# A change to a kernel

A Trainium2 kernel in raw Bass. Each change is traced through the code before it is run; then its result is given, and at the end why.

## The inputs

From the reference program:

~~~python
kernel_name = 'mk_xattn_ffn_d1_seqx_r4_7472c3'
~~~

The reference program's inputs, by name, type and shape:

~~~text
x: float32 [64, 128, 512]
ctx_2048: float32 [64, 128, 512]
L0_xattn_Wq: float32 [512, 2048]
L0_xattn_Wk: float32 [512, 512]
L0_xattn_Wv: float32 [512, 512]
L0_xattn_Wo: float32 [2048, 512]
L0_xattn_q_norm_w: float32 [128]
L0_xattn_k_norm_w: float32 [128]
L0_ffn_gate_w: float32 [12, 512]
L0_ffn_w1: float32 [12, 64, 512]
L0_ffn_w2: float32 [12, 512, 64]
L0_ffn_w3: float32 [12, 64, 512]
~~~

## The kernel

This version passes the check below. Parts that the changes do not touch are left out, as marked.

~~~python
from contextlib import ExitStack
import numpy as np
import concourse.bass as bass
from concourse import mybir
from concourse.alu_op_type import AluOpType as ALU
NB, SEQ, HID = 64, 128, 512
NH, NG, HD = 16, 4, 128
HPG = NH // NG
NC = HID // 128
NU = NB * NG
T = NB * SEQ
E, F = 12, 64
CAP = -(-T * 5 // (4 * E))
NT = -(-CAP // 128)
CP = NT * 128
STRIDE = 2 * CP
LIST1 = E * STRIDE
SPARE = LIST1 + E * CP
BIG = 1 << 20
ATTN_EPS, LN_EPS = 1e-6, 1e-5
def experts(nc, gt, w13, w2T, out):
    f32, i32 = mybir.dt.float32, mybir.dt.int32
    ACT = mybir.ActivationFunctionType
# ... lines 24 to 65 stand in the diff
        to_i = [sb(f"to_{i}", [128, NT, 2], i32) for i in range(2)]
        xg = [sb(f"xg_{i}", [128, NT, HID]) for i in range(2)]
# ... lines 68 to 109 stand in the diff
                wait_apart(pool, (d_from[i], 16 * j + 16), (xg_used[i], j))
                for t in range(NT):
                    nc.gpsimd.indirect_dma_start(
                        out=xg[i][:, t, :], out_offset=None, in_=xn2_d,
                        in_offset=bass.IndirectOffsetOnAxis(ap=from_i[i][:, t, 0:1], axis=0),
                        bounds_check=T - 1, oob_is_err=False).then_inc(d_g[i], 16)
            def scatter_add(j, i):
                e = 2 * j + i
                wait_apart(pool, (d_to[i], 16 * j + 16), (d_add[1 - i], 16 * NT * (j + i)))
                for t in range(NT):
                    wait_apart(pool, (yev_done[t % 2], CNT[t % 2] * e + t // 2 + 1))
                    nc.gpsimd.indirect_dma_start(
                        out=out, out_offset=bass.IndirectOffsetOnAxis(ap=to_i[i][:, t, 0:1], axis=0),
                        in_=yb[i][:, t, :], in_offset=None, compute_op=ALU.add).then_inc(d_add[i], 16)
# ... lines 124 to 142 stand in the diff
        def _(pe):
            def transposes(j, i):
# ... lines 145 to 186 stand in the diff
                step(j, 0)
# ... lines 188 to 222 stand in the diff
                step(j, 0)
                step(j, 1)
            step(PAIRS - 1, 0)
# ... lines 226 to 248 stand in the diff
                step(j, 0)
                step(j, 1)
            step(PAIRS - 1, 0)
            step(PAIRS - 1, 1, more=False)
def build(nc, x, xT, cT, wq, wk, wv, wo, qw, kw, gateT, w13, w2T, out):
    f32, f32r, bf16, i32, u32 = (mybir.dt.float32, mybir.dt.float32r, mybir.dt.bfloat16,
                                 mybir.dt.int32, mybir.dt.uint32)
    ACT = mybir.ActivationFunctionType
    AX = mybir.AxisListType
    xn2_d = nc.dram_tensor("xn2_scratch", (T, HID), f32, kind="Internal").ap()
    table_d = nc.dram_tensor("token_table", (SPARE + CP, 2), i32, kind="Internal").ap()
    def wait(eng, sem, n, apart=False):
        if isinstance(n, int) and n <= 0:
            return
        if apart:
            wait_apart(eng, (sem, n))
        else:
            eng.wait_ge(sem, n)
    def wait_apart(eng, *pairs):
        with ExitStack() as regs:
            values = []
            for s, n in pairs:
                if not isinstance(n, int):
                    reg = regs.enter_context(eng.register(f"wait_{s.name}_{nc.next_id()}"))
                    eng.reg_add(reg, n, 0)
                    n = reg
                values.append((s, n))
            eng.wait_ge(s_const, 1)
            for s, n in values:
                if not (isinstance(n, int) and n <= 0):
                    eng.wait_ge(s, n)
    keep = ExitStack()
    with keep:
        def sem(name):
            return keep.enter_context(nc.semaphore(name))
        def psum(name):
            return keep.enter_context(nc.psum_tensor(name, [128, 512], f32))
        ident = keep.enter_context(nc.sbuf_tensor("ident", [128, 128], f32))
        ones_b = keep.enter_context(nc.sbuf_tensor("ones_b", [128, 128], bf16))
        macc = keep.enter_context(nc.sbuf_tensor("macc", [128, 2 * E], bf16))
        pb = [psum(f"pb{i}") for i in range(8)]
        s_table, s_const = sem("s_table_scattered"), sem("s_const")
        with ExitStack() as ctx:
            def sb(name, shape, dt=f32):
                return ctx.enter_context(nc.sbuf_tensor(name, shape, dt))
            wqp = [sb(f"wq_{p}", [128, NC, NH * HD], f32r) for p in ("hi", "lo")]
            wkvp = [sb(f"wkv_{p}", [128, 2, NC, NG * HD], f32r) for p in ("hi", "lo")]
            wop = [sb(f"wo_{p}", [128, NH, HID], f32r) for p in ("hi", "lo")]
            xp = [sb(f"x_{p}", [128, NC, 128], f32r) for p in ("hi", "lo")]
            cp = [sb(f"c_{p}", [128, NC, 128], f32r) for p in ("hi", "lo")]
            qp = [sb(f"q_{p}", [128, HPG, 128], f32r) for p in ("hi", "lo")]
            kp = [sb(f"k_{p}", [128, NG, 128], f32r) for p in ("hi", "lo")]
            vp = [sb(f"v_{p}", [128, NG, HD], f32r) for p in ("hi", "lo")]
            ptp = [sb(f"pt_{p}", [128, HPG, 128], f32r) for p in ("hi", "lo")]
            otp = [sb(f"ot_{p}", [128, HPG, 128], f32r) for p in ("hi", "lo")]
# ... lines 304 to 333 left out
            Q_B, K_B, V_B, S_B, PT_B, QT_B, OT_B, WO_B = pb
            d_w = [sem("d_w_even"), sem("d_w_odd")]
# ... lines 336 to 338 left out
            df_done, e10_done, den_done, w0_done, w1_done = (sem(n) for n in (
# ... lines 340 to 362 left out
            block = ctx.enter_context(nc.Block())
# ... lines 364 to 378 left out
            def _(sp):
                sp.dma_start(gate[:, :, :], gateT).then_inc(d_small, 16)
                sp.dma_start(qw_s, qw).then_inc(d_small, 16)
                sp.dma_start(kw_s, kw).then_inc(d_small, 16)
                for l, (kind, n) in enumerate(LOTS):
                    if l >= 2:
                        sp.wait_ge(w_lo, l - 1)
# ... lines 386 to 391 left out
                    sp.dma_start(stage(l), src).then_inc(d_w[l % 2], 16)
                sp.wait_ge(s_const, 1)
                sp.dma_start(table_d[LIST1:, :].rearrange("(e p t) o -> p e (t o)", p=128, t=NT),
                             sentinel[:, :, :].rearrange("p t o -> p (t o)")[:, None, :].broadcast_to(
                                 [128, E + 1, 2 * NT])).then_inc(d_sent, 16)
                sp.dma_start(out[T:T + CP, :], x.rearrange("b t n -> (b t) n")[0:CP, :]).then_inc(d_sent, 16)
                sp.wait_ge(w_lo, NLOT)
                raw_v = raw.rearrange("p (c t) -> p c t", c=NC)
                def load_c(b):
                    wait(sp, x_lo, b)
                    sp.dma_start(raw_v, cT[b]).then_inc(d_c, 16)
                def load_x(b):
                    wait(sp, c_lo, b + 1)
                    sp.dma_start(raw_v, xT[b]).then_inc(d_x, 16)
                def load_stat(b):
                    wait(sp, bx_done, b)
                    sp.dma_start(x_stat, x[b]).then_inc(d_xs, 16)
                def load_res(b):
                    wait_apart(sp, (xn2_done, b), (d_x1, 16 * b))
                    sp.dma_start(x_res, x[b]).then_inc(d_xr, 16)
                def store_x1(b):
                    wait(sp, x1_done, b + 1)
                    sp.dma_start(out[bass.ds(b * 128, 128), :], x_res).then_inc(d_x1, 16)
                def store_xn2(b):
                    wait_apart(sp, (xn2_done, b + 1))
                    sp.dma_start(xn2_d[bass.ds(b * 128, 128), :], xn2).then_inc(d_xn2, 16)
# ... lines 418 to 439 left out
                sp.wait_ge(d_x1, 16 * NB)
                sp.wait_ge(d_xn2, 16 * NB)
                sp.wait_ge(d_sent, 32)
            @block.tensor
            def _(pe):
                pe.wait_ge(s_mw, 1)
                for n in range(4):
                    l = QLOT + n
                    pe.wait_ge(d_w[l % 2], 16 * (l // 2 + 1))
# ... lines 449 to 452 left out
                PARTS = ((0, 0), (0, 1), (1, 0))
                def project(bank, lhs, rhs):
                    n = 0
                    for c in range(NC):
                        for a, b_ in PARTS:
                            mm = nc.tensor.matmul(bank[:, :], lhs[a][:, c, :], rhs[b_][:, c, :],
# ... lines 459 to 474 left out
                def transpose_q(b, g):
# ... lines 476 to 478 left out
                    for h in range(HPG):
                        tr = nc.tensor.transpose(QT_B[:, h * 128:(h + 1) * 128],
                                                 q_nat[:, h * 128:(h + 1) * 128], ident[:, :])
                    tr.then_inc(q_tr, 1)
                def transpose_k(b):
                    wait(pe, k_sc, b + 1)
                    for g in range(NG):
                        tr = nc.tensor.transpose(K_B[:, g * 128:(g + 1) * 128],
                                                 k_nat[:, g * 128:(g + 1) * 128], ident[:, :])
                    tr.then_inc(k_tr, 1)
                def scores(b, g):
# ... lines 490 to 494 left out
                    for h in range(HPG):
                        for n, (a, b_) in enumerate(PARTS):
                            mm = nc.tensor.matmul(S_B[:, h * 128:(h + 1) * 128], qp[a][:, h, :],
                                                  kp[b_][:, g, :], start=(n == 0), stop=(n == 2))
                    mm.then_inc(sc_done, 1)
                def transpose_p(b, g):
# ... lines 501 to 503 left out
                    for h in range(HPG):
                        tr = nc.tensor.transpose(PT_B[:, h * 128:(h + 1) * 128],
                                                 probs[:, h * 128:(h + 1) * 128], ident[:, :])
                    tr.then_inc(pt_done, 1)
                def attend(b, g):
                    u = 4 * b + g
                    wait(pe, v_lo, b + 1)
                    wait(pe, pt_lo, u + 1)
                    wait(pe, ot_lo, u)
                    if g == 3:
                        wait(pe, pos_read_count, b)
                    for n, (a, b_) in enumerate(PARTS):
# ... lines 516 to 533 stand in the diff
                    wait(pe, k_lo, b + 2)
                    for c in range(NC):
                        tr = nc.tensor.transpose(K_B[:, c * 128:(c + 1) * 128],
                                                 xn2[:, c * 128:(c + 1) * 128], ident[:, :])
                    tr.then_inc(xt_done, 1)
                def route(b):
                    wait(pe, xt_cp, b + 1)
                    for c in range(NC):
                        mm = nc.tensor.matmul(K_B[:, 0:E], xn2T[:, c * 128:(c + 1) * 128], gate[:, c, :],
                                              start=(c == 0), stop=(c == NC - 1))
                    mm.then_inc(lg_done, 1)
                def positions(b):
# ... lines 546 to 548 left out
                    nc.tensor.matmul(OT_B[:, 0:2 * E], tri[:, :], mask, start=True, stop=False)
                    nc.tensor.matmul(OT_B[:, 0:2 * E], ones_b[:, :], macc[:, :],
# ... lines 551 to 560 left out
                def body(b, first=False, last=False):
                    for g in range(NG):
                        has_prev = not (first and g == 0)
                        has_next = not (last and g == NG - 1)
                        prev = (b, g - 1) if g else (b - 1, NG - 1)
                        nxt = (b, g + 1) if g < NG - 1 else (b + 1, 0)
                        scores(b, g)
                        if has_prev:
                            attend(*prev)
                        if g == 3 and not last:
                            keys(b + 1)
                            values(b + 1)
                        if has_next:
                            queries(*nxt)
                        if g == 2 and not first:
# ... lines 576 to 600 stand in the diff
                                             xn2[:, c * 128:(c + 1) * 128], ident[:, :])
                tr.then_inc(xt_done, 1)
                route(NB - 1)
                pe.wait_ge(mk, NB)
                pe.wait_ge(mac, NB)
                pe.wait_ge(ot_lo, NU)
                nc.tensor.matmul(OT_B[:, 0:2 * E], tri[:, :], mask, start=True, stop=False)
                nc.tensor.matmul(OT_B[:, 0:2 * E], ones_b[:, :], macc[:, :],
                                 start=False, stop=True).then_inc(pos_done, 1)
            @block.scalar
            def _(act):
                for l, (kind, n) in enumerate(LOTS):
                    if kind == "q":
                        act.wait_ge(w_cent, l - QLOT + 1)
                    else:
                        act.wait_ge(d_w[l % 2], 16 * (l // 2 + 1))
                    nc.scalar.copy(lot_parts(l)[0], stage(l)).then_inc(w_hi, 1)
                raw_v = raw.rearrange("p (c t) -> p c t", c=NC)
                def split_c(b):
                    wait(act, d_c, 16 * (b + 1))
                    wait(act, v_done, b)
                    nc.scalar.copy(cp[0][:, :, :], raw_v).then_inc(c_hi, 1)
                def split_x(b):
                    wait(act, d_x, 16 * (b + 1))
                    wait(act, q_done, 4 * b)
                    nc.scalar.copy(xp[0][:, :, :], raw_v).then_inc(x_hi, 1)
                def copy_k(b):
# ... lines 628 to 630 left out
                    nc.scalar.copy(k_nat, K_B[:, :]).then_inc(k_cp, 1)
                def split_k(b):
                    wait(act, k_tr, b + 1)
                    wait(act, sc_done, 4 * b)
                    if isinstance(b, int) and b == 0:
                        act.wait_ge(wqk_done, 1)
                    nc.scalar.activation(kp[0][:, :, :], K_B[:, :].rearrange("p (g t) -> p g t", g=NG),
                                         ACT.Copy, scale=wqk).then_inc(k_hi, 1)
                def split_v(b):
                    wait(act, v_done, b + 1)
                    wait(act, ot_done, 4 * b)
                    nc.scalar.copy(vp[0][:, :, :], V_B[:, :].rearrange("p (g t) -> p g t", g=NG)).then_inc(v_hi, 1)
                def copy_q(b, g):
# ... lines 644 to 647 left out
                    nc.scalar.copy(q_nat, Q_B[:, :]).then_inc(q_cp, 1)
                def split_q(b, g):
# ... lines 650 to 652 left out
                    nc.scalar.copy(qp[0][:, :, :], QT_B[:, :].rearrange("p (h t) -> p h t", h=HPG)).then_inc(q_hi, 1)
# ... lines 654 to 662 left out
                def split_p(b, g):
# ... lines 664 to 666 left out
                    nc.scalar.copy(ptp[0][:, :, :], PT_B[:, :].rearrange("p (h t) -> p h t", h=HPG)).then_inc(pt_hi, 1)
                def split_o(b, g):
# ... lines 669 to 671 left out
                    nc.scalar.copy(otp[0][:, :, :], OT_B[:, :].rearrange("p (h t) -> p h t", h=HPG)).then_inc(ot_hi, 1)
# ... lines 673 to 676 left out
                def copy_xt(b, keys_after=True):
# ... lines 678 to 680 left out
                    nc.scalar.copy(xn2T, K_B[:, :]).then_inc(xt_cp, 1)
                act.wait_ge(w_lo, NLOT)
                split_c(0)
                split_x(0)
                copy_k(0)
                copy_q(0, 0)
                split_k(0)
                split_q(0, 0)
                def body(b, first=False, last=False):
                    for g in range(NG):
                        prev = (b, g - 1) if g else (b - 1, NG - 1)
                        nxt = (b, g + 1) if g < NG - 1 else (b + 1, 0)
                        if not (first and g == 0):
                            split_o(*prev)
# ... lines 695 to 702 stand in the diff
                        if not (last and g == NG - 1):
                            copy_q(*nxt)
                        if g == 2 and not first:
# ... lines 706 to 716 stand in the diff
                    body(b)
                body(NB - 1, last=True)
                split_o(NB - 1, NG - 1)
                copy_xt(NB - 1, keys_after=False)
                exp_diff(NB - 1)
            @block.vector
            def _(dve):
                def minus(part, whole):
                    return nc.vector.tensor_tensor(part[1], whole, part[0].bitcast(f32), ALU.subtract)
                nc.vector.memset(mean_w[:, :], 1.0 / HID).then_inc(s_mw, 1)
                nc.vector.memset(neghalf, -0.5)
                nc.vector.memset(macc[:, :], 0.0)
                nc.vector.memset(list_off[:, 0:1], 0.0)
                nc.vector.memset(list_off[:, 1:2], float(LIST1)).then_inc(mac, 1)
                dve.wait_ge(d_small, 48)
                nc.vector.tensor_tensor(wqk, qw_s, kw_s, ALU.mult).then_inc(wqk_done, 1)
                for l, (kind, n) in enumerate(LOTS):
                    if kind == "q":
                        dve.wait_ge(w_mean, n + 1)
                        nc.vector.tensor_tensor(stage(l), stage(l),
                                                pb[n][:, None, :].broadcast_to([128, NC, 512]),
                                                ALU.subtract).then_inc(w_cent, 1)
                    dve.wait_ge(w_hi, l + 1)
                    hi, lo = lot_parts(l)
                    nc.vector.tensor_tensor(lo, stage(l), hi.bitcast(f32), ALU.subtract).then_inc(w_lo, 1)
                raw_v = raw.rearrange("p (c t) -> p c t", c=NC)
# ... lines 743 to 746 left out
                def split_c(b):
                    wait(dve, c_hi, b + 1)
                    minus(all3(cp), raw_v).then_inc(c_lo, 1)
# ... lines 750 to 759 left out
                def square_k(b):
                    wait(dve, k_cp, b + 1)
                    wait(dve, k_m, b)
                    wait(dve, q_sq, 4 * b)
                    for g in range(NG):
                        kk = k_nat[:, g * 128:(g + 1) * 128]
                        sq = nc.vector.tensor_tensor_reduce(out=junk[:, g, :], in0=kk, in1=kk, scale=1.0, scalar=0.0,
                                                            op0=ALU.mult, op1=ALU.add, accum_out=k_ssq[:, g:g + 1])
                    sq.then_inc(k_sq, 1)
                def scale_k(b):
                    wait(dve, k_r, b + 1)
                    kv = k_nat.rearrange("p (g t) -> p g t", g=NG)
                    nc.vector.tensor_tensor(kv, kv, k_rms[:, :, None].broadcast_to([128, NG, 128]),
                                            ALU.mult).then_inc(k_sc, 1)
                def split_k(b):
                    wait(dve, k_hi, b + 1)
                    nc.vector.scalar_tensor_tensor(out=kp[1][:, :, :], in0=view(K_B), scalar=wqk,
                                                   in1=kp[0][:, :, :].bitcast(f32), op0=ALU.mult,
                                                   op1=ALU.subtract).then_inc(k_lo, 1)
# ... lines 779 to 816 left out
                def split_o(b, g):
                    wait(dve, ot_hi, 4 * b + g + 1)
                    minus(all3(otp), view(OT_B)).then_inc(ot_lo, 1)
                def residual(b):
                    wait(dve, wo_used, 4 * b + 4)
                    wait(dve, d_xr, 16 * (b + 1))
                    nc.vector.tensor_tensor(x_res, x_res, WO_B[:, :], ALU.add).then_inc(x1_done, 1)
                def stats_2(b):
                    wait(dve, x1_done, b + 1)
                    nc.vector.bn_stats(bn_2, x_res).then_inc(b2_done, 1)
                    wait(dve, b2_done, b + 1, apart=True)
                    wait(dve, ve2_done, b)
                    wait(dve, xn2_done, b)
                    nc.vector.bn_aggr(mv_2, bn_2).then_inc(mv2_done, 1)
# ... lines 831 to 836 left out
                def copy_logits(b):
                    wait(dve, lg_done, b + 1)
                    nc.vector.tensor_copy(lg, K_B[:, 0:E]).then_inc(lg_cp, 1)
# ... lines 840 to 853 left out
                def place(b):
                    wait(dve, pos_done, b + 1)
                    nc.vector.tensor_tensor(posm, OT_B[:, 0:2 * E], mask, ALU.mult).then_inc(pm, 1)
                    wait(dve, mac, b + 1)
                    nc.vector.tensor_tensor(macc[:, :], macc[:, :], mask, ALU.add).then_inc(mac, 1)
                    wait(dve, e10_done, b + 1)
                    nc.vector.tensor_scalar(den, e10, 1.0, None, ALU.add).then_inc(den_done, 1)
# ... lines 861 to 863 left out
                    wait(dve, den_done, b + 1)
# ... lines 865 to 867 left out
                    nc.vector.tensor_scalar(over, pos2, float(CAP), float(BIG), ALU.is_ge, ALU.mult).then_inc(ov, 1)
# ... lines 869 to 874 left out
                    nc.vector.tensor_copy(entry_t[:, :, 0], tokf.broadcast_to([128, 2])).then_inc(tok_i, 1)
# ... lines 876 to 885 left out
                split_c(0)
                split_x(0)
                stats_x(0)
                square_k(0)
                square_q(0, 0)
                scale_k(0)
                split_k(0)
                split_q(0, 0)
                def body(b, first=False, last=False):
                    for g in range(NG):
                        prev = (b, g - 1) if g else (b - 1, NG - 1)
                        nxt = (b, g + 1) if g < NG - 1 else (b + 1, 0)
                        if g == 1 and not first:
                            residual(b - 1)
                        if g == 3 and not first:
                            copy_logits(b - 1)
                        maxima(b, g)
                        if not (first and g == 0):
                            split_o(*prev)
                        if g == 0:
                            split_v(b)
                        if g == 2 and not first:
                            norm2(b - 1)
# ... lines 909 to 931 stand in the diff
                body(1)
                with dve.Fori(2, NB - 1) as b:
                    body(b)
                body(NB - 1, last=True)
                split_o(NB - 1, NG - 1)
                residual(NB - 1)
                stats_2(NB - 1)
                norm2(NB - 1)
                copy_logits(NB - 1)
                choose(NB - 1)
                place(NB - 1)
            @block.gpsimd
            def _(pool):
                nc.gpsimd.memset(ident[:, :], 0.0)
                nc.gpsimd.memset(ones_b[:, :], 1.0)
                nc.gpsimd.memset(tri[:, :], 1.0)
                nc.gpsimd.iota(iota12[:, :], pattern=[[1, E]], base=0, channel_multiplier=0,
# ... lines 949 to 952 left out
                nc.gpsimd.iota(sentinel[:, :, 0], pattern=[[1, NT]], base=T,
                               channel_multiplier=NT).then_inc(s_zero, 1)
# ... lines 955 to 963 left out
                def rms_k(b):
                    wait(pool, k_sq, b + 1, apart=True)
                    nc.gpsimd.tensor_scalar(k_ms, k_ssq, 1.0 / HD, ATTN_EPS, ALU.mult, ALU.add).then_inc(k_m, 1)
                    wait(pool, k_m, b + 1)
                    wait(pool, k_sc, b)
                    nc.gpsimd.tensor_tensor(k_rms, k_ms, neghalf, ALU.pow).then_inc(k_r, 1)
                def rms_q(b, g):
                    u = 4 * b + g
                    wait(pool, q_sq, u + 1)
                    if g == 0:
                        wait(pool, eps_done, b + 1)
                    nc.gpsimd.tensor_tensor(q_ms, q_ssq, eps_x.broadcast_to([128, HPG]), ALU.add).then_inc(q_m, 1)
                    wait(pool, q_m, u + 1)
                    wait(pool, exp_done, u)
                    nc.gpsimd.tensor_tensor(q_rms, q_ms, neghalf, ALU.pow).then_inc(q_r, 1)
# ... lines 979 to 984 left out
                def scatter(b):
                    wait_apart(pool, (dst_rdy, b + 1), (w1_done, b + 1))
                    for k in range(2):
                        nc.gpsimd.indirect_dma_start(
                            out=table_d, out_offset=bass.IndirectOffsetOnAxis(ap=dst[:, k:k + 1], axis=0),
                            in_=entry_t[:, k, :], in_offset=None, bounds_check=SPARE - 1,
                            oob_is_err=False).then_inc(s_table, 16)
                pool.wait_ge(mac, 1)
                pool.wait_ge(d_sent, 32)
                eps_of_x(0)
                rms_k(0)
                rms_q(0, 0)
                def body(b, first=False, last=False):
# ... lines 998 to 1009 stand in the diff
                body(1)
                with pool.Fori(2, NB - 1) as b:
                    body(b)
                body(NB - 1, last=True)
                rstd2(NB - 1)
                scatter(NB - 1)
                pool.wait_ge(s_table, 32 * NB)
        experts(nc, gt=dict(wait=wait, wait_apart=wait_apart, sem=sem, pb=pb, ident=ident, ones_b=ones_b,
                            macc=macc, xn2_d=xn2_d, table_d=table_d), w13=w13, w2T=w2T, out=out)
    return nc
def kernel(x, ctx_2048, L0_xattn_Wq, L0_xattn_Wk, L0_xattn_Wv, L0_xattn_Wo, L0_xattn_q_norm_w,
# ... lines 1021 to 1023 left out
    def by_width(a):
        a = np.asarray(a)
        return np.ascontiguousarray(a.reshape(NB, SEQ, NC, 128).transpose(0, 3, 2, 1))
    def pieces(a):
        return np.ascontiguousarray(a.reshape(NC, 128, -1).transpose(1, 0, 2))
    w1, w2, w3 = (np.asarray(a) for a in (L0_ffn_w1, L0_ffn_w2, L0_ffn_w3))
    w13 = np.concatenate([w1, w3], axis=1).transpose(0, 2, 1)
    w13 = np.ascontiguousarray(w13.reshape(E, NC, 128, 2 * F).transpose(0, 2, 1, 3))
    arrays = {
# ... lines 1033 to 1036 left out
        "gateT": pieces(np.asarray(L0_ffn_gate_w).T), "w13": w13,
        "w2T": np.ascontiguousarray(w2.transpose(0, 2, 1)),
# ... lines 1039 to 1046 left out
~~~

## The check

Each version is built for the chip and then run in the instruction-level simulator with its race detector on. The run must end, and the outputs must be finite and agree with the reference within bounds. A version can fail by a data race, a semaphore race, a deadlock, NaN or inf, wrong values, a read of memory that it has not written, or a refusal by the build. The simulator fills memory that was never written with NaN and refuses most reads of bytes that still belong to an earlier tile.

## Change 1, to the kernel above

~~~diff
--- before.py
+++ after.py
@@ -24,42 +24,9 @@
     wait, wait_apart, sem, pb, ident, ones_b, macc, xn2_d, table_d = (gt[k] for k in (
         "wait", "wait_apart", "sem", "pb", "ident", "ones_b", "macc", "xn2_d", "table_d"))
     with ExitStack() as ctx:
-        tot = ctx.enter_context(nc.sbuf_tensor("tot", [128, E], f32))
-        first_n = ctx.enter_context(nc.sbuf_tensor("first_n", [128, E], i32))
-        s_tot, s_min, s_n = sem("totals_done"), sem("totals_clipped"), sem("first_n_done")
-        d_join = [sem("d_joined_even"), sem("d_joined_odd")]
-        d_tail = sem("d_tail")
-        block = ctx.enter_context(nc.Block())
-        @block.tensor
-        def _(pe):
-            nc.tensor.matmul(pb[0][:, 0:2 * E], ones_b[:, :], macc[:, :], start=True, stop=True).then_inc(s_tot, 1)
-        @block.vector
-        def _(dve):
-            dve.wait_ge(s_tot, 1)
-            nc.vector.tensor_scalar(tot[:, :], pb[0][:, 0:E], float(CAP), None, ALU.min).then_inc(s_min, 1)
-            dve.wait_ge(s_min, 1)
-            nc.vector.tensor_copy(first_n[:, :], tot[:, :]).then_inc(s_n, 1)
-        def join(eng, p):
-            eng.wait_ge(s_n, 1)
-            for e in range(p, E, 2):
-                n = eng.value_load(first_n[0:1, e:e + 1], min_val=0, max_val=CAP)
-                eng.dma_start(table_d[bass.ds(n + e * STRIDE, CP), :],
-                              table_d[LIST1 + e * CP:LIST1 + (e + 1) * CP, :]).then_inc(d_join[p], 16)
-        @block.scalar
-        def _(act):
-            join(act, 1)
-        @block.sync
-        def _(sp):
-            join(sp, 0)
-            for p in range(2):
-                sp.wait_ge(d_join[p], 16 * (E // 2))
-            sp.dma_start(table_d[0:E * STRIDE, :].rearrange("(e s) o -> e s o", e=E)[:, CAP:CP, :],
-                         table_d[SPARE + CAP:SPARE + CP, :][None, :, :].broadcast_to([E, CP - CAP, 2])
-                         ).then_inc(d_tail, 16)
-            sp.wait_ge(d_tail, 16)
-    with ExitStack() as ctx:
         def sb(name, shape, dt=f32):
             return ctx.enter_context(nc.sbuf_tensor(name, shape, dt))
+        tot, first_n = sb("tot", [128, E]), sb("first_n", [128, E], i32)
         w13_s = [sb(f"w13_{i}", [128, NC, 2 * F]) for i in range(2)]
         w2_s = [sb(f"w2_{i}", [F, HID]) for i in range(2)]
         from_i = [sb(f"from_{i}", [128, NT, 2], i32) for i in range(2)]
@@ -68,42 +35,82 @@
         xgT = sb("xgT", [128, NC, CP])
         h3, g13, eg, hT = (sb(nm, [F, CP]) for nm in ("h3", "g13", "eg", "hT"))
         yb = [sb(f"yb_{i}", [128, NT, HID]) for i in range(2)]
-        d_w = [sem(f"d_expert_w{i}") for i in range(2)]
+        T_B, H_B, Y_B = [pb[0], pb[1], pb[6], pb[7]], pb[2:4], pb[4:6]
+        s_tot, s_min, s_n = sem("totals_done"), sem("totals_clipped"), sem("first_n_done")
+        d_join = [sem("d_joined_even"), sem("d_joined_odd")]
+        d_tail = sem("d_tail")
+        d_w13 = [sem(f"d_w13_{i}") for i in range(2)]
+        d_w2 = [sem(f"d_w2_{i}") for i in range(2)]
         d_from = [sem(f"d_from{i}") for i in range(2)]
         d_to = [sem(f"d_to{i}") for i in range(2)]
         d_g = [sem(f"d_gathered{i}") for i in range(2)]
         d_add = [sem(f"d_added{i}") for i in range(2)]
-        w_used = [sem(f"expert_w_used{i}") for i in range(2)]
+        w2_used = [sem(f"w2_used{i}") for i in range(2)]
         xg_used = [sem(f"xg_used{i}") for i in range(2)]
         s_z = sem("xg_zeroed")
-        tr_done = [sem("xg_tr_even"), sem("xg_tr_odd")]
-        ev_done = [sem("xgT_even"), sem("xgT_odd")]
+        tr_done, ev_done = sem("xg_transposed"), sem("xgT_copied")
         y_done = [sem("y_even"), sem("y_odd")]
         yev_done = [sem("yb_even"), sem("yb_odd")]
-        h_done, h3_done, g_done, e_done, dn_done, rc_done, hs_done, hT_used = (sem(nm) for nm in (
-            "h_done", "h3_copied", "g13_done", "exp_g_done", "den_done", "recip_done", "h_silu_done", "hT_used"))
+        h_done, h3_done, g_done, e_done, dn_done, rc_done, hs_done = (sem(nm) for nm in (
+            "h_done", "h3_copied", "g13_done", "exp_g_done", "den_done", "recip_done", "h_silu_done"))
         block = ctx.enter_context(nc.Block())
         HALF = [(0, 512), (512, CP)]
         CNT = [(NT + 1) // 2, NT // 2]
         PAIRS = E // 2
+        def join(eng, p):
+            eng.wait_ge(s_n, 1)
+            for e in range(p, E, 2):
+                n = eng.value_load(first_n[0:1, e:e + 1], min_val=0, max_val=CAP)
+                eng.dma_start(table_d[bass.ds(n + e * STRIDE, CP), :],
+                              table_d[LIST1 + e * CP:LIST1 + (e + 1) * CP, :]).then_inc(d_join[p], 16)
         @block.sync
         def _(sp):
-            def entries(e):
-                return table_d[bass.ds(e * STRIDE, CP), :].rearrange("(p t) o -> p t o", t=NT)
-            def load(j, i):
-                e = 2 * j + i
-                wait_apart(sp, (d_g[i], 16 * NT * j))
-                sp.dma_start(from_i[i][:, :, :], entries(e)).then_inc(d_from[i], 16)
-                wait(sp, w_used[i], j)
-                sp.dma_start(w13_s[i][:, :, :], w13[e]).then_inc(d_w[i], 16)
-                sp.dma_start(w2_s[i][:, :], w2T[e]).then_inc(d_w[i], 16)
-                wait_apart(sp, (d_add[i], 16 * NT * j))
-                sp.dma_start(to_i[i][:, :, :], entries(e)).then_inc(d_to[i], 16)
-            load(0, 0)
-            load(0, 1)
-            with sp.Fori(1, PAIRS) as j:
-                load(j, 0)
-                load(j, 1)
+            def load_w13(j, i):
+                sp.dma_start(w13_s[i][:, :, :], w13[2 * j + i]).then_inc(d_w13[i], 16)
+            def load_w2(j, i):
+                sp.dma_start(w2_s[i][:, :], w2T[2 * j + i]).then_inc(d_w2[i], 16)
+            def entries(j, i):
+                return table_d[bass.ds((2 * j + i) * STRIDE, CP), :].rearrange("(p t) o -> p t o", t=NT)
+            def load_from(j, i):
+                sp.dma_start(from_i[i][:, :, :], entries(j, i)).then_inc(d_from[i], 16)
+            def load_to(j, i):
+                sp.dma_start(to_i[i][:, :, :], entries(j, i)).then_inc(d_to[i], 16)
+            def ahead_3(j, i):
+                n = (j + 1 + i, 1 - i)
+                wait_apart(sp, (d_g[1 - i], 16 * NT * (j + i + 1)))
+                load_from(*n)
+                wait_apart(sp, (h_done, 2 * (2 * j + i + 2)))
+                load_w13(*n)
+            def ahead_2(j, i):
+                wait_apart(sp, (w2_used[i], j + 1))
+                load_w2(j + 1, i)
+                wait_apart(sp, (d_add[i], 16 * NT * (j + 1)))
+                load_to(j + 1, i)
+            for i in range(2):
+                load_w13(0, i)
+                load_w2(0, i)
+            join(sp, 0)
+            for p in range(2):
+                sp.wait_ge(d_join[p], 16 * (E // 2))
+            sp.dma_start(table_d[0:E * STRIDE, :].rearrange("(e s) o -> e s o", e=E)[:, CAP:CP, :],
+                         table_d[SPARE + CAP:SPARE + CP, :][None, :, :].broadcast_to([E, CP - CAP, 2])
+                         ).then_inc(d_tail, 16)
+            sp.wait_ge(d_tail, 16)
+            for i in range(2):
+                load_from(0, i)
+            for i in range(2):
+                load_to(0, i)
+            sp.wait_ge(d_g[0], 16 * NT)
+            load_from(1, 0)
+            sp.wait_ge(h_done, 2)
+            load_w13(1, 0)
+            with sp.Fori(0, PAIRS - 2) as j:
+                for i in range(2):
+                    ahead_3(j, i)
+                    ahead_2(j, i)
+            ahead_3(PAIRS - 2, 0)
+            ahead_2(PAIRS - 2, 0)
+            ahead_2(PAIRS - 2, 1)
         @block.gpsimd
         def _(pool):
             def gather(j, i):
@@ -124,19 +131,18 @@
             for i in range(2):
                 nc.gpsimd.memset(xg[i][:, :, :], 0.0).then_inc(s_z, 1)
             pool.wait_ge(s_z, 2)
-            gather(0, 0)
-            gather(0, 1)
-            scatter_add(0, 0)
-            gather(1, 0)
-            scatter_add(0, 1)
-            gather(1, 1)
-            with pool.Fori(1, PAIRS - 1) as j:
-                scatter_add(j, 0)
-                gather(j + 1, 0)
-                scatter_add(j, 1)
-                gather(j + 1, 1)
-            scatter_add(PAIRS - 1, 0)
-            scatter_add(PAIRS - 1, 1)
+            for e in range(3):
+                gather(e // 2, e % 2)
+            for e in range(2):
+                gather((e + 3) // 2, (e + 3) % 2)
+                scatter_add(0, e)
+            with pool.Fori(1, PAIRS - 2) as j:
+                for i in range(2):
+                    gather(j + 1 + i, 1 - i)
+                    scatter_add(j, i)
+            gather(PAIRS - 1, 1)
+            for e in range(E - 4, E):
+                scatter_add(e // 2, e % 2)
             for i in range(2):
                 pool.wait_ge(d_add[i], 16 * NT * PAIRS)
         @block.tensor
@@ -145,42 +151,42 @@
                 e = 2 * j + i
                 pe.wait_ge(d_g[i], 16 * NT * (j + 1))
                 for t in range(NT):
-                    p = t % 2
-                    wait(pe, ev_done[p], CNT[p] * e + t // 2)
+                    wait(pe, ev_done, NT * e + max(0, t - 3))
                     for c in range(NC):
-                        tr = nc.tensor.transpose(pb[p][:, c * 128:(c + 1) * 128],
+                        tr = nc.tensor.transpose(T_B[t % 4][:, c * 128:(c + 1) * 128],
                                                  xg[i][:, t, c * 128:(c + 1) * 128], ident[:, :])
-                    tr.then_inc(tr_done[p], 1)
-                pe.wait_ge(tr_done[(NT - 1) % 2], CNT[(NT - 1) % 2] * (e + 1))
-                pe.sem_inc(xg_used[i], 1)
+                    tr.then_inc(tr_done, 1)
             def up(j, i):
                 e = 2 * j + i
-                pe.wait_ge(d_w[i], 32 * (j + 1))
-                for p in range(2):
-                    pe.wait_ge(ev_done[p], CNT[p] * (e + 1))
+                pe.wait_ge(tr_done, NT * (e + 1))
+                pe.sem_inc(xg_used[i], 1)
+                pe.wait_ge(d_w13[i], 16 * (j + 1))
+                pe.wait_ge(ev_done, NT * (e + 1))
                 for k, (lo, hi) in enumerate(HALF):
                     wait(pe, g_done, 2 * e)
                     for c in range(NC):
-                        mm = nc.tensor.matmul(pb[2 + k][:, 0:hi - lo], w13_s[i][:, c, :], xgT[:, c, lo:hi],
+                        mm = nc.tensor.matmul(H_B[k][:, 0:hi - lo], w13_s[i][:, c, :], xgT[:, c, lo:hi],
                                               start=(c == 0), stop=(c == NC - 1))
                     mm.then_inc(h_done, 1)
             def down(j, i):
                 e = 2 * j + i
+                pe.wait_ge(d_w2[i], 16 * (j + 1))
                 pe.wait_ge(hs_done, e + 1)
                 for t in range(NT):
                     p = t % 2
-                    wait(pe, yev_done[p], CNT[p] * e + max(0, t // 2 - 1))
-                    nc.tensor.matmul(pb[4 + t % 4][:, :], hT[:, t * 128:(t + 1) * 128], w2_s[i][:, :],
+                    wait(pe, yev_done[p], CNT[p] * e + t // 2)
+                    nc.tensor.matmul(Y_B[p][:, :], hT[:, t * 128:(t + 1) * 128], w2_s[i][:, :],
                                      start=True, stop=True).then_inc(y_done[p], 1)
                 pe.wait_ge(y_done[(NT - 1) % 2], CNT[(NT - 1) % 2] * (e + 1))
-                pe.sem_inc(w_used[i], 1)
-                pe.sem_inc(hT_used, 1)
+                pe.sem_inc(w2_used[i], 1)
             def step(j, i, more=True):
-                up(j, i)
                 if more:
                     transposes(j + i, 1 - i)
+                    up(j + i, 1 - i)
                 down(j, i)
+            nc.tensor.matmul(pb[0][:, 0:2 * E], ones_b[:, :], macc[:, :], start=True, stop=True).then_inc(s_tot, 1)
             transposes(0, 0)
+            up(0, 0)
             step(0, 0)
             step(0, 1)
             with pe.Fori(1, PAIRS - 1) as j:
@@ -188,35 +194,35 @@
                 step(j, 1)
             step(PAIRS - 1, 0)
             step(PAIRS - 1, 1, more=False)
-        def copy_tiles(eng, copy, p, j, i):
-            e = 2 * j + i
-            wait(eng, h_done, 2 * e)
-            for n, t in enumerate(range(p, NT, 2)):
-                eng.wait_ge(tr_done[p], CNT[p] * e + n + 1)
-                copy(xgT[:, :, t * 128:(t + 1) * 128],
-                     pb[p][:, :].rearrange("p (c t) -> p c t", c=NC)).then_inc(ev_done[p], 1)
         def weigh_outputs(eng, scaled, p, j, i):
             e = 2 * j + i
             wait(eng, d_to[i], 16 * j + 16)
             wait(eng, d_add[i], 16 * NT * j)
             for n, t in enumerate(range(p, NT, 2)):
                 eng.wait_ge(y_done[p], CNT[p] * e + n + 1)
-                scaled(yb[i][:, t, :], pb[4 + t % 4][:, :], to_i[i][:, t, 1:2].bitcast(f32)).then_inc(yev_done[p], 1)
+                scaled(yb[i][:, t, :], Y_B[p][:, :], to_i[i][:, t, 1:2].bitcast(f32)).then_inc(yev_done[p], 1)
         @block.scalar
         def _(act):
-            def step(j, i, more=True):
+            def first_half(j, i):
                 e = 2 * j + i
+                wait(act, h_done, 2 * e)
+                for t in range(NT):
+                    act.wait_ge(tr_done, NT * e + t + 1)
+                    nc.scalar.copy(xgT[:, :, t * 128:(t + 1) * 128],
+                                   T_B[t % 4][:, :].rearrange("p (c t) -> p c t", c=NC)).then_inc(ev_done, 1)
                 wait(act, g_done, 2 * e)
                 for k, (lo, hi) in enumerate(HALF):
                     act.wait_ge(h_done, 2 * e + k + 1)
-                    nc.scalar.copy(h3[:, lo:hi], pb[2 + k][F:2 * F, 0:hi - lo]).then_inc(h3_done, 1)
+                    nc.scalar.copy(h3[:, lo:hi], H_B[k][F:2 * F, 0:hi - lo]).then_inc(h3_done, 1)
                 act.wait_ge(g_done, 2 * e + 2)
                 wait(act, hs_done, e)
                 nc.scalar.activation(eg[:, :], g13[:, :], ACT.Exp, scale=-1.0).then_inc(e_done, 1)
+            def step(j, i, more=True):
                 if more:
-                    copy_tiles(act, nc.scalar.copy, 0, j + i, 1 - i)
+                    first_half(j + i, 1 - i)
                 weigh_outputs(act, lambda o, x, w: nc.scalar.activation(o, x, ACT.Copy, scale=w), 0, j, i)
-            copy_tiles(act, nc.scalar.copy, 0, 0, 0)
+            join(act, 1)
+            first_half(0, 0)
             step(0, 0)
             step(0, 1)
             with act.Fori(1, PAIRS - 1) as j:
@@ -226,23 +232,33 @@
             step(PAIRS - 1, 1, more=False)
         @block.vector
         def _(dve):
-            def step(j, i, more=True):
+            def products(j, i):
                 e = 2 * j + i
                 for k, (lo, hi) in enumerate(HALF):
                     dve.wait_ge(h3_done, 2 * e + k + 1)
-                    nc.vector.tensor_tensor(g13[:, lo:hi], pb[2 + k][0:F, 0:hi - lo], h3[:, lo:hi],
+                    nc.vector.tensor_tensor(g13[:, lo:hi], H_B[k][0:F, 0:hi - lo], h3[:, lo:hi],
                                             ALU.mult).then_inc(g_done, 1)
+            def silu(j, i):
+                e = 2 * j + i
                 dve.wait_ge(e_done, e + 1)
                 nc.vector.tensor_scalar(eg[:, :], eg[:, :], 1.0, None, ALU.add).then_inc(dn_done, 1)
                 dve.wait_ge(dn_done, e + 1)
                 nc.vector.reciprocal(eg[:, :], eg[:, :]).then_inc(rc_done, 1)
                 dve.wait_ge(rc_done, e + 1)
-                wait(dve, hT_used, e)
+                wait(dve, w2_used[(1 - i)], j + i)
                 nc.vector.tensor_tensor(hT[:, :], g13[:, :], eg[:, :], ALU.mult).then_inc(hs_done, 1)
+            def step(j, i, more=True):
                 if more:
-                    copy_tiles(dve, nc.vector.tensor_copy, 1, j + i, 1 - i)
+                    products(j + i, 1 - i)
                 weigh_outputs(dve, lambda o, x, w: nc.vector.tensor_scalar(o, x, w, None, ALU.mult), 1, j, i)
-            copy_tiles(dve, nc.vector.tensor_copy, 1, 0, 0)
+                if more:
+                    silu(j + i, 1 - i)
+            dve.wait_ge(s_tot, 1)
+            nc.vector.tensor_scalar(tot[:, :], pb[0][:, 0:E], float(CAP), None, ALU.min).then_inc(s_min, 1)
+            dve.wait_ge(s_min, 1)
+            nc.vector.tensor_copy(first_n[:, :], tot[:, :]).then_inc(s_n, 1)
+            products(0, 0)
+            silu(0, 0)
             step(0, 0)
             step(0, 1)
             with dve.Fori(1, PAIRS - 1) as j:
@@ -516,18 +532,17 @@
                         mm = nc.tensor.matmul(OT_B[:, :], vp[a][:, g, :], ptp[b_][:, :, :],
                                               start=(n == 0), stop=(n == 2))
                     mm.then_inc(ot_done, 1)
-                def out_project(b, g, half):
-                    u = 4 * b + g
-                    if half == 0:
+                def out_project(b, g, h):
+                    u = 4 * b + g
+                    if h == 0:
                         wait(pe, ot_lo, u + 1)
                         if g == 0:
                             wait(pe, x1_done, b)
-                    for h in (2 * half, 2 * half + 1):
-                        for n, (a, b_) in enumerate(PARTS):
-                            mm = nc.tensor.matmul(WO_B[:, :], otp[a][:, h, :], wop[b_][:, g * HPG + h, :],
-                                                  start=(g == 0 and h == 0 and n == 0),
-                                                  stop=(g == NG - 1 and h == HPG - 1 and n == 2))
-                    if half == 1:
+                    for n, (a, b_) in enumerate(PARTS):
+                        mm = nc.tensor.matmul(WO_B[:, :], otp[a][:, h, :], wop[b_][:, g * HPG + h, :],
+                                              start=(g == 0 and h == 0 and n == 0),
+                                              stop=(g == NG - 1 and h == HPG - 1 and n == 2))
+                    if h == HPG - 1:
                         mm.then_inc(wo_used, 1)
                 def transpose_x(b):
                     wait(pe, xn2_done, b + 1)
@@ -576,25 +591,28 @@
                             transpose_x(b - 1)
                         if has_prev:
                             out_project(*prev, 0)
+                        if g == 3 and not last:
+                            transpose_k(b + 1)
+                        if has_prev:
+                            out_project(*prev, 1)
                         if has_next:
                             transpose_q(*nxt)
                         transpose_p(b, g)
-                        if g == 3 and not last:
-                            transpose_k(b + 1)
                         if g == 2 and not first:
                             route(b - 1)
                         if g == 3 and not first:
                             positions(b - 1)
                         if has_prev:
-                            out_project(*prev, 1)
+                            out_project(*prev, 2)
+                            out_project(*prev, 3)
                 body(0, first=True)
                 body(1)
                 with pe.Fori(2, NB - 1) as b:
                     body(b)
                 body(NB - 1, last=True)
                 attend(NB - 1, NG - 1)
-                out_project(NB - 1, NG - 1, 0)
-                out_project(NB - 1, NG - 1, 1)
+                for h in range(HPG):
+                    out_project(NB - 1, NG - 1, h)
                 pe.wait_ge(xn2_done, NB)
                 for c in range(NC):
                     tr = nc.tensor.transpose(K_B[:, c * 128:(c + 1) * 128],
@@ -695,8 +713,6 @@
                         if g == 0:
                             split_v(b)
                         exps(b, g)
-                        if g == 1 and not last:
-                            split_c(b + 1)
                         if g == 3 and not last:
                             split_x(b + 1)
                             copy_k(b + 1)
@@ -706,11 +722,13 @@
                             copy_xt(b - 1)
                         if g == 3 and not first:
                             exp_diff(b - 1)
+                        if g == 3 and not last:
+                            split_k(b + 1)
                         if not (last and g == NG - 1):
                             split_q(*nxt)
                         split_p(b, g)
-                        if g == 3 and not last:
-                            split_k(b + 1)
+                        if g == 0 and not last:
+                            split_c(b + 1)
                 body(0, first=True)
                 body(1)
                 with act.Fori(2, NB - 1) as b:
@@ -909,23 +927,22 @@
                         if g == 3 and not first:
                             choose(b - 1)
                         normalise(b, g)
-                        if g == 1 and not first:
-                            stats_2(b - 1)
-                        if g == 1 and not last:
-                            split_c(b + 1)
                         if g == 3 and not last:
                             split_x(b + 1)
+                            square_k(b + 1)
                             stats_x(b + 1)
-                            square_k(b + 1)
+                            scale_k(b + 1)
                         if not (last and g == NG - 1):
                             square_q(*nxt)
                         if g == 3 and not last:
-                            scale_k(b + 1)
+                            split_k(b + 1)
                         if not (last and g == NG - 1):
                             split_q(*nxt)
                         split_p(b, g)
-                        if g == 3 and not last:
-                            split_k(b + 1)
+                        if g == 0 and not last:
+                            split_c(b + 1)
+                        if g == 1 and not first:
+                            stats_2(b - 1)
                         if g == 3 and not first:
                             place(b - 1)
                 body(0, first=True)
@@ -998,12 +1015,12 @@
                     for g in range(NG):
                         nxt = (b, g + 1) if g < NG - 1 else (b + 1, 0)
                         if g == 3 and not last:
+                            rms_k(b + 1)
                             eps_of_x(b + 1)
-                            rms_k(b + 1)
+                        if not (last and g == NG - 1):
+                            rms_q(*nxt)
                         if g == 1 and not first:
                             rstd2(b - 1)
-                        if not (last and g == NG - 1):
-                            rms_q(*nxt)
                         if g == 3 and not first:
                             scatter(b - 1)
                 body(0, first=True)
~~~

### Trace

1. Hunks in order.
- Lines 24-65: the separate totals/join block goes; `tot` and `first_n` join the expert buffers.
- Lines 68-109: `T_B` = pb[0,1,6,7], `H_B` = pb[2:4], `Y_B` = pb[4:6]; new `d_w13`, `d_w2`, `w2_used`, single `tr_done`/`ev_done`; `hT_used` removed; SP order rewritten (`ahead_3`, `ahead_2`).
- Pool: gathers run three experts ahead of `scatter_add`.
- PE: `up(e+1)` now precedes `down(e)`.
- ACT does all `xgT` copies; DVE splits into `products` and `silu`.
- Attention: `out_project` per head, `transpose_k`, `split_k`, `split_c`, `stats_2`, `square_k`, `scale_k` reordered; pool `rms_k`, `rstd2` moved.

2. Constants: T=8192, CAP=854, NT=7, CP=896, STRIDE=1792, CNT=[4,3], PAIRS=6. The largest join destination ends at 854+896=1750, below 1792. Expert buffers take about 95 KB per partition, far below the limit.

3. Removed block, hence a removed barrier. Can transposes overwrite pb[0] while DVE reads the totals? PE's `transposes(0, 0)` waits `d_g[0]` at 112. That gather waits `d_from`, loaded after `d_tail`, which follows `join`, which waits `s_n`, raised after DVE read pb[0]. Ordered. `first_n` is read only after `s_n`. The tail DMA waits 96 on each `d_join`, so both queues' overlapping table writes have landed.

4. SP indices. `ahead_3(j, i)` with e=2j+i loads expert 2(j+1+i)+1-i = e+3. First trip e=0: expert 3 after `d_g[1]`≥112 and `h_done`≥4, so gather 1 and up 1 are finished. Middle (2,1), e=5: expert 8 in slot 0, `d_g[0]`≥448 (experts 0,2,4,6), `h_done`≥14. Last is e=8, expert 11. Expert 2 is the prologue's. `ahead_2` loads e+2 for e=0..9, giving 2..11 after `w2_used[i]`≥j+1 and `d_add[i]`≥112(j+1). Every expert is loaded exactly once.

5. Can later increments satisfy those DMA waits early? `gather(e+3)` needs the `d_from` value that SP issues only after its `d_g` wait. `scatter_add(e+2)` needs `d_to`, issued only after SP's `d_add` wait. Weight semaphores carry one DMA at a time. The Trainium skill warns that DMAs in flight sharing a semaphore blur intermediate values; here only full totals of all seven are awaited.

6. Pool: gathers 0,1,2, then 3, scatter 0, 4, scatter 1; loop j=1..3 does gathers 5..10 and scatters 2..7; then gather 11 and scatters 8..11. `scatter_add` waits the preceding expert's additions through `d_add[1 - i]`: e=3 waits `d_add[0]`≥224, experts 0 and 2.

7. PSUM. Transpose tile t waits `ev_done`≥7e+max(0,t-3); t=4 reuses T_B[0] after copy 0, t=6 reuses T_B[2] after copy 2, and t=0 waits all 7e copies. `down` tile t waits `CNT[p] * e + t // 2`, all earlier evictions of Y_B[p]. H_B is rewritten after `g_done`≥2e, when DVE, itself behind ACT by `h3_done`, has read both banks. No PSUM collision.

8. xgT: ACT waits `h_done`≥2e before copying expert e, so up(e-1) has read it; `up` waits `ev_done`≥7(e+1). h3 waits `g_done`. eg waits `hs_done`≥e. For hT, `wait(dve, w2_used[(1 - i)], j + i)`: e=1 needs `w2_used[0]`≥1, e=2 needs `w2_used[1]`≥1, e=11 needs `w2_used[0]`≥6; each is down(e-1). `xg_used` is raised after PE waits `tr_done`≥7(e+1).

9. g13 is the delicate buffer. Formerly down(e) waited `hs_done` before up(e+1); now up(e+1) comes first. So `products(1)` may write g13 straight after silu(0)'s multiply reads it, both on DVE with no intervening wait that covers that multiply. Does this race? The Trainium skill calls the Vector queue strict FIFO, and its measured same-engine hazards are reads after writes; here the earlier instruction reads and the later one writes. It also says the next op does not start until the pipe empties, with a relaxed case for visibility of results. The earlier reads are issued ahead of the later writes. ACT's exp read is covered because silu waited `e_done`. The silicon order favours safety, though how the detector treats this same-engine pair is not printed.

10. Cycle? Step e on PE: T(e+1), up(e+1), down(e). up needs first_half's copies and products(e); down needs silu(e), which needs down(e-1). ACT's first_half(e+1) needs silu(e), whose inputs precede it. DVE weighs odd outputs of e before silu(e+1) waits down(e); ACT weighs even ones after first_half(e+1). SP's ahead_3(e) needs up(e+1), whose w13 came from ahead_3(e-2); ahead_2(e) needs scatter(e), whose gather(e+3) was fed by ahead_3(e). It closes without a cycle, also at the ends: `step(PAIRS - 1, 1, more=False)` does only down(11).

11. Attention g=3. DVE: square_k, stats_x, scale_k, square_q. Pool: rms_k, eps_of_x, rms_q in matching order. PE: transpose_k (needs scale_k), then transpose_q, transpose_p. ACT: copy_k, copy_q, exp_diff, split_k, split_q, split_p; DVE follows likewise. K_B is rewritten by transpose_k after `k_sc`, hence after copy_k; transpose_x(b) waits `k_lo`≥b+2. choose precedes normalise, so exp_diff gets its input before split_k. square_k still waits `q_sq` for junk; square_q's own waits are left out, but scale_k between them waits `k_r`, which follows `k_sq`.

12. `split_c(b+1)` at g=0 waits `v_done`≥b+1, raised in the previous body, and `d_c`, from `load_c` behind `x_lo`≥b+1, also raised there. If SP puts `store_x1(b-1)` before that `load_c`, DVE would stall before residual; SP's body order is left out, so this cannot be decided. `stats_2` at the end of g=1 still precedes norm2 in g=2, and pool's rms_q before rstd2 depends on an earlier square_q.

13. `out_project` in four pieces keeps start only at g=0,h=0,n=0, stop and `wo_used` at the last head; intervening matmuls use other banks, so accumulation in WO_B holds.

14. Weighing: no printed fault. The riskiest new access is `products` writing g13 after silu's read, closed only by DVE's queue order; next is the unseen SP order around `load_c`. The forecast is a pass, with a data race on g13 as the main alternative.

Verdict before the run: it passes the check (chance of passing: 68 in 100).

### Result

The version failed with a data race.

~~~text
RaceCondition: Single-core race (core 0)
WRITE(g13) without proper synchronization with prior op READ(g13) which is DVE instruction #6299, but this WRITE is only synchronized with DVE instructions through #6298.
Prior Instruction I-4524 : DVE TensorTensor wait:S[recip_done]>=1 out=[dt.float32@hT_set:[[896, 64], [1, 896]]] in=[dt.float32@g13_set:[[896, 64], [1, 896]], dt.float32@eg_set:[[896, 64], [1, 896]]] op=AluOpType.mult  update:S[h_silu_done]++1
Current Instruction I-4526 : DVE TensorTensor wait:S[h3_copied]>=3 out=[dt.float32@g13_set:[[896, 64], [1, 512]]] in=[dt.float32@pb2_set:[[512, 64], [1, 512]], dt.float32@h3_set:[[896, 64], [1, 512]]] op=AluOpType.mult  update:S[g13_done]++1
~~~

## Trying a fix

Step 9 names this fault: READ(g13) #6299 is silu(0)'s multiply, which raises `hs_done`; the WRITE is `products(1)`, first half, carrying only `h3_copied>=3` and synchronized through #6298. A repair can make `products` wait for `hs_done` of all earlier experts.

~~~diff
--- before.py
+++ after.py
@@ -235,4 +235,5 @@
             def products(j, i):
                 e = 2 * j + i
+                wait(dve, hs_done, e)
                 for k, (lo, hi) in enumerate(HALF):
                     dve.wait_ge(h3_done, 2 * e + k + 1)
~~~

`hs_done` reaches e when silu(e-1) has read g13, so both halves of `products(e)` are ordered behind it. That multiply stands earlier on the same queue and needs nothing later from DVE, so no cycle arises; e=0 skips the wait. The other reused buffers, `h3`, `eg`, `hT` and `yb`, have explicit waits. The remaining risk is a later fault in the rotated expert loop, or a wrong value the race report hid. Chance of passing: 87 in 100.

The patched version passed the check.

The run confirms that waiting for `hs_done` before `products` writes `g13` clears the race and that the remaining experts finish with accepted values; the patched version was not run on a chip. The wait cures the fault and keeps PE's new order. It gives up only any overlap on DVE between the multiply of `silu` and the `products` next in its queue. The change's other hunks were tested only together, none alone.

## Why change 1 failed

The deciding rule comes from the message: position in the DVE queue is not accepted as order for this write after a read. Before the change, `down(e)` stood ahead of `up(e+1)`, so `h3_done` implied the multiply had finished.

Harm on a chip is unclear, not run: the Trainium skill's VectorE page says an instruction that is not held starts before the pipe empties, but its measured same-engine cases are stale reads after writes.

The trace in hindsight. Step 9 found the exact pair and the lost order, and then closed it on "The silicon order favours safety". It let queue order stand in for a completion wait, while admitting that how the detector treats the pair "is not printed". The VectorE page limits the pipe-drain statement: a next op that is not held starts earlier. Step 9 left this limit out and named only "a relaxed case for visibility of results".

The printed code showed the gap. It spends waits on DVE's own results, as in `dve.wait_ge(rc_done, e + 1)`, and nothing in `products` waits on `hs_done`. Following `h3_done` back through ACT and `up` reaches no completion of the previous `silu`.

Step 14 then ranked a pair with no completion wait as a pass, although it named the `g13` race as the main alternative. Its other worry, `load_c`, did not stop the patched version, which leaves that order unchanged.

To carry over. When work on another engine is moved ahead of a wait, recheck every buffer whose reuse had been ordered only through that wait; for VectorE, the checker wants, before the later write, an explicit drain or a wait, direct or through another engine, that follows from the completion of the earlier read, and queue position alone is not enough.
